# A change to a kernel

A Trainium2 kernel in raw Bass. Each change is traced through the code before it is run; then its result is given, and at the end why.

## The inputs

From the reference program:

~~~python
kernel_name = 'mk_macaron_d2_jaxref_r8_97e4b3'
~~~

The reference program's inputs, by name, type and shape:

~~~text
L0_attn_x: float32 [32, 256, 128]
L0_attn_time_decay: float32 [128]
L0_attn_time_mix_k: float32 [1, 1, 128]
L0_attn_time_mix_v: float32 [1, 1, 128]
L0_attn_time_mix_r: float32 [1, 1, 128]
L0_attn_Wk: float32 [128, 128]
L0_attn_Wv: float32 [128, 128]
L0_attn_Wr: float32 [128, 128]
L0_attn_Wo: float32 [128, 128]
L0_attn_ln_g: float32 [128]
L0_attn_ln_b: float32 [128]
L0_ffn_gate_w: float32 [128, 8]
L0_ffn_w1: float32 [8, 128, 512]
L0_ffn_w2: float32 [8, 512, 128]
L1_attn_Wq: float32 [128, 128]
L1_attn_Wk: float32 [128, 128]
L1_attn_Wv: float32 [128, 128]
L1_attn_Wo: float32 [128, 128]
L1_attn_Wig: float32 [128, 4]
L1_attn_big: float32 [4]
L1_attn_Wfg: float32 [128, 4]
L1_attn_bfg: float32 [4]
L1_attn_norm_w: float32 [4, 32]
L1_attn_Wdown: float32 [128, 128]
L1_ffn_w_gate: float32 [128, 8]
L1_ffn_w_g: float32 [8, 128, 176]
L1_ffn_w_u: float32 [8, 128, 176]
L1_ffn_w_d: float32 [8, 176, 128]
~~~

## The kernel

This version passes the check below. Parts that the changes do not touch are left out, as marked.

~~~python
import itertools
import math
from contextlib import ExitStack
import concourse.bass as bass
from concourse import mybir
F32 = mybir.dt.float32
F32R = mybir.dt.float32r
U32 = mybir.dt.uint32
I32 = mybir.dt.int32
BF16 = mybir.dt.bfloat16
ACT = mybir.ActivationFunctionType
ALU = mybir.AluOpType
AX = mybir.AxisListType
P = 128
B, T, C = 32, 256, 128
TP = T // P
# ... lines 17 to 22 left out
EP = E // 2
# ... lines 24 to 26 left out
NH, DH = 4, 32
# ... lines 28 to 68 left out
class Chain:
# ... lines 70 to 73 left out
    def link(self, eng, ins, passed=None):
        self.k += 1
        ins.then_inc(self.sem, 1)
        if passed is not None:
            apart(eng, self.sem, self.base + self.b * self.per + self.k, passed)
        else:
            eng.wait_ge(self.sem, self.base + self.b * self.per + self.k)
    def end(self):
        assert self.k == self.per, (self.k, self.per)
class Memory:
    def __init__(self, nc, base):
        self.nc, self.at, self.top = nc, base, 0
    def take(self, name, shape, dtype=F32):
# ... lines 87 to 92 left out
        assert self.at <= self.nc.sbuf_usable_end, (name, self.at)
        return t
class Shared:
    def __init__(self, nc, ctx, args, out):
        self.nc, self.ctx, self.args, self.out = nc, ctx, args, out
        self.mem = Memory(nc, (nc.sbuf_base + 63) // 64 * 64)
        m = self.mem
        self.rows = m.take("X", [P, NT, ROW])
        self.X = self.rows[:, :, 0:C]
        self.ident = m.take("ident", [P, P])
# ... lines 103 to 110 left out
        self.psum = ctx.enter_context(nc.psum_tensor("banks", [P, 8, 512], F32))
        self.banks = [self.psum[:, i, :] for i in range(8)]
# ... lines 113 to 126 left out
    def constants(self, pool):
        nc = self.nc
        pool.memset(self.ident[:, :], 0.0).then_inc(self.consts, 1)
# ... lines 130 to 135 left out
        pool.affine_select(out=self.ident[:, :], in_=self.ident[:, :], compare_op=ALU.not_equal, fill=1.0,
# ... lines 137 to 139 left out
class Moments:
    def __init__(self, sh):
        mem, self.sh = sh.mem, sh
# ... lines 143 to 150 left out
        for n, kind in enumerate(LAYERS):
# ... lines 152 to 208 left out
    def rstd(self, pool, layer, k, count, b, tiles, u):
        n, ch = layer * B + b, self.chains[layer]
        sm = self.small[:, u, :, tiles]
        flat = lambda t: t[:, bass.ds(b, count), :].rearrange("p a t -> p (a t)")
# ... lines 213 to 216 left out
        pool.tensor_tensor(flat(self.nm), mean, one, ALU.mult)
        ch.link(pool, pool.tensor_scalar(sm[:, 0, :], var, 1.0, EPS_LN, ALU.mult, ALU.add))
        if LAYERS[layer] == "rwkv":
# ... lines 220 to 224 left out
            i = pool.tensor_tensor(flat(self.rs), sm[:, 1, :], sm[:, 3, :], ALU.mult)
        elif LAYERS[layer] == "mlstm":
            ch.link(pool, pool.tensor_tensor(flat(self.rs), sm[:, 0, :], half, ALU.pow))
            i = pool.tensor_tensor(flat(self.shift), flat(self.nm), flat(self.rs), ALU.mult)
        else:
            i = pool.tensor_tensor(flat(self.rs), sm[:, 0, :], half, ALU.pow)
        ch.end()
        i.then_inc(self.scaled, count)
class Normed:
    def __init__(self, sh, tag, mem, two_steps=True):
# ... lines 235 to 239 left out
        m, at = self.sh.moments, bass.ds(b - self.o, 1)
# ... lines 241 to 251 left out
    def scalar(self, act, b, u):
        act.wait_ge(self.sh.moments.scaled, self.layer * B + b + 1)
        m = self.sh.moments
        for t in range(TP):
            i = act.activation(self.xn[:, u, t, :], self.sh.X[:, TP * b + t, :], ACT.Identity,
                               scale=m.rs[:, b, t:t + 1], bias=m.shift[:, b, t:t + 1])
        i.then_inc(self.done, 1)
class Dispatch:
    NONE = 2.0
    CONSTS = 9
    def __init__(self, sh, mem, runs):
# ... lines 263 to 265 left out
        self.ones = mem.take("rt_ones", [P, P], BF16)
# ... lines 267 to 273 left out
    def constants(self, pool):
        made = self.made
        pool.memset(self.upper[:, :], 1.0).then_inc(made, 1)
        pool.memset(self.ones[:, :], 1.0).then_inc(made, 1)
        pool.memset(self.blank_row[:, :], 0.0).then_inc(made, 1)
        pool.memset(self.ones28[:, :], 1.0).then_inc(made, 1)
        pool.memset(self.sh.rows[:, :, RS + 1:], 0.0).then_inc(made, 1)
        pool.iota(self.sh.rows[:, :, META + 3].bitcast(I32), [[1, NT]], base=0, channel_multiplier=NT).then_inc(made, 1)
# ... lines 282 to 292 left out
class Top2(Layer):
# ... lines 294 to 339 left out
        self.pu, self.ph, self.py, self.px = (sh.psum[:, 0:2, :], sh.psum[:, 2:4, :]), bk[4], bk[5:7], bk[7]
# ... lines 341 to 362 left out
        part, link = place
        order = self.ORDERS[self.run]
        before = order[:order.index((r, part))]
# ... lines 366 to 387 left out
    def turn(self, pe, k):
        pe.wait_ge(self.sh.x_done, (self.layer - 1) * B + k + 1)
        need(pe, self.xT_done, self.o + k - 1)
        for t in range(TP):
            i = pe.transpose(self.pt[k % 2][:, t * P:(t + 1) * P], self.sh.X[:, TP * k + t, :], self.sh.ident[:, :])
# ... lines 393 to 418 left out
    def rank(self, pe, r):
# ... lines 420 to 425 left out
        for t in range(RT):
            after = self.onehot[:, u, t:t + 1, :].to_broadcast([P, RT - t, G])
            i = pe.matmul(out[:, t + 1:RT + 1, :], d.ones[:, :], after, start=False, stop=(t == RT - 1))
        i.then_inc(self.ranked, 1)
    def arrange_sums(self, pe):
# ... lines 431 to 433 left out
        pe.matmul(self.pplace[:, 1:2], d.ones[:, :], self.page_open[:, 0:1], start=True, stop=True).then_inc(self.arranged, 1)
# ... lines 435 to 437 left out
    def tensor(self, pe):
        sh, w, ident = self.sh, self.w, self.sh.ident
# ... lines 440 to 454 left out
        def turn_in(i, u):
# ... lines 456 to 458 left out
            pe.transpose(self.px[:, 0:P], self.xs[:, m, 0:C], ident[:, :]).then_inc(self.x_ready, 1)
# ... lines 460 to 465 left out
        def up(i, u):
# ... lines 467 to 470 left out
            for n, at in enumerate(pairs):
# ... lines 472 to 477 left out
        def turn_h(i, u):
            pe.wait_ge(self.h_done, self.count(i, u))
            need(pe, self.hlo_done, self.count(i, u, -1))
            for n, at in enumerate(self.CHUNKS):
                m = pe.transpose(self.ph[:, n * P:(n + 1) * P], self.h[:, u % 2, at:at + P], ident[:, :])
            m.then_inc(self.h_ready, 1)
        def down(i, u):
# ... lines 485 to 489 left out
            for n, (tile, at) in enumerate(((w.w[:, first:], a), (w.mixed, p), (w.w[:, first + 2 * C:], b))):
# ... lines 491 to 528 left out
    def up_lo(self, dve, first, last):
        sh, w = self.sh, self.w
        for e in range(first, last):
            dve.wait_ge(sh.weights_hi, w.ups_from() + e + 1)
            dve.tensor_tensor(w.up_lo[:, e, :], self.pw[e % 4][:, 0:self.UP], w.up_hi[:, e, :].bitcast(F32),
                              ALU.subtract).then_inc(sh.weights_lo, 1)
# ... lines 535 to 572 left out
    def link(self, dve, ins, place=None):
        self.k += 1
        ins.then_inc(self.route, 1)
        dve.wait_ge(self.route, self.k)
        assert place is None or self.k == self.mark(*place), (self.k, place)
# ... lines 578 to 585 left out
    def choose(self, dve, r):
        sh, d, RT, E8, G = self.sh, self.dispatch, self.RT, E, self.PAIRS
        link = lambda ins, place=None: self.link(dve, ins, place)
        by = lambda t: t.unsqueeze(2).to_broadcast([P, RT, E8])
        col = lambda c, r: sh.rows[:, r * RT:(r + 1) * RT, c]
# ... lines 591 to 601 left out
        link(dve.tensor_tensor(gap8, sc, by(tk(0)), ALU.subtract), (r, self.SCORES_READ))
        yield
        link(dve.scalar_tensor_tensor(out=key8, in0=gap8, scalar=0.0, in1=desc, op0=ALU.is_ge, op1=ALU.mult))
# ... lines 605 to 607 left out
        link(dve.scalar_tensor_tensor(out=gap8, in0=eq8, scalar=-BIG, in1=gap8, op0=ALU.mult, op1=ALU.add))
# ... lines 609 to 623 left out
        link(dve.scalar_tensor_tensor(out=tk(9), in0=tk(7), scalar=-13.0, in1=tk(7), op0=ALU.add, op1=ALU.mult))
        link(dve.scalar_tensor_tensor(out=tk(10), in0=tk(9), scalar=-0.5, in1=tk(8), op0=ALU.mult, op1=ALU.add))
# ... lines 626 to 640 left out
        link(dve.reciprocal(tk(14), tk(13)))
# ... lines 642 to 652 left out
    def page(self, dve, r):
        d, RT, G = self.dispatch, self.RT, self.PAIRS
        link = lambda ins, place=None: self.link(dve, ins, place)
# ... lines 656 to 667 left out
        link(dve.tensor_tensor(pg(3), nb1, nb0, ALU.subtract))
        link(dve.tensor_tensor_scan(pg(4), d.ones28[:, :], pg(3), 0.0, ALU.mult, ALU.add))
        dve.tensor_tensor(self.alloc[:, r + 1, :], self.alloc[:, r, :], pg(4)[:, G - 1:G], ALU.add)
        link(dve.tensor_tensor(pg(5), pg(4), pg(3), ALU.subtract))
        link(dve.tensor_scalar(pg(6), pg(5), self.alloc[:, r, :], float(P), ALU.add, ALU.mult))
        link(dve.tensor_tensor(pg(7), pg(6), pg(2), ALU.subtract))
        link(dve.tensor_tensor(pg(7), pg(7), d0, ALU.subtract))
        dve.tensor_tensor(pg(8), n0, d0, ALU.add)
        dve.tensor_tensor(pg(9), pg(2), d0, ALU.add)
        link(dve.scalar_tensor_tensor(out=pg(4), in0=pg(3), scalar=0.0, in1=pg(7), op0=ALU.is_gt, op1=ALU.mult))
        link(dve.tensor_tensor(d1, d0, pg(4), ALU.add))
        at, more = self.wide[:, 0, :, :], self.wide[:, 1, :, :]
# ... lines 680 to 686 left out
    def arrange(self, dve):
# ... lines 688 to 693 left out
        def link(ins):
            done[0] += 1
            ins.then_inc(self.arranged, 1)
            dve.wait_ge(self.arranged, done[0])
# ... lines 698 to 700 left out
        dve.scalar_tensor_tensor(out=free, in0=nb, scalar=float(P), in1=n, op0=ALU.mult, op1=ALU.subtract)
        link(dve.scalar_tensor_tensor(out=page, in0=d, scalar=1.0 / P, in1=nb, op0=ALU.mult, op1=ALU.add))
        link(dve.scalar_tensor_tensor(out=free, in0=page, scalar=col(0), in1=free, op0=ALU.is_equal, op1=ALU.mult))
# ... lines 704 to 709 left out
        link(dve.scalar_tensor_tensor(out=col(4), in0=cum, scalar=-1.0, in1=k, op0=ALU.mult, op1=ALU.add))
        link(dve.scalar_tensor_tensor(out=col(5), in0=col(4), scalar=-2.0, in1=k, op0=ALU.mult, op1=ALU.add))
        link(dve.scalar_tensor_tensor(out=col(5), in0=total, scalar=-1.0, in1=col(5), op0=ALU.mult, op1=ALU.add))
        link(dve.tensor_scalar(col(5), col(5), float(P), None, ALU.add))
        link(dve.tensor_tensor(col(6), col(5), col(3), ALU.mult))
        dve.tensor_scalar(self.page_place[:, :], sh.iota_tok[:, 0:P], col(4), col(6), ALU.subtract,
# ... lines 716 to 719 left out
        assert done[0] + 1 == self.ARRANGED * (self.run + 1), done
    def vector(self, dve):
# ... lines 722 to 730 left out
        assert self.k == self.begun(1) - 1, (self.k, self.begun(1))
        def xlo(i, u):
            dve.wait_ge(self.xhi_done, self.count(i, u))
            dve.tensor_tensor(self.xlo[:, u % 2, :], self.px[:, 0:P], self.xhi[:, u % 2, :].bitcast(F32),
                              ALU.subtract).then_inc(self.xlo_done, 1)
# ... lines 736 to 743 left out
        def hlo(i, u):
            dve.wait_ge(self.hhi_done, self.count(i, u))
            dve.tensor_tensor(self.hlo[:, u % 4, :], self.ph[:, 0:3 * P], self.hhi[:, u % 4, :].bitcast(F32),
                              ALU.subtract).then_inc(self.hlo_done, 1)
# ... lines 748 to 765 left out
    def centring(self, pool):
        if not self.run:
            apart(pool, *self.w.free, self.sh.passed)
            pool.tensor_scalar(self.w.centre[:, :], self.sh.ident[:, :], 1.0, -1.0 / C, ALU.mult, ALU.add).then_inc(self.w.gate_steps, 1)
    def send_rows(self, pool, r, first=0, last=RT):
# ... lines 771 to 773 left out
        for t in range(r * self.RT + first, r * self.RT + last):
            pool.indirect_dma_start(d.region[self.run], bass.IndirectOffsetOnAxis(ap=self.slot[:, t:t + 1], axis=0),
                                    self.sh.rows[:, t, :], None).then_inc(self.sent_last if r == self.EARLY else self.sent, 16)
# ... lines 777 to 800 left out
    def sync(self, sp):
# ... lines 802 to 827 left out
        rows = d.y[self.run].rearrange("(p n) c -> p n c", p=P)
        for c in range(XC):
            part = slice(c * NT // XC, (c + 1) * NT // XC)
            sp.dma_start(self.sh.X[:, part, :], rows[:, part, :]).then_inc(self.sh.x_loaded[c], 16)
# ... lines 832 to 867 left out
class Choice(Layer):
    GB = 4
    NGRP = B // GB
    GS = GB * CAP
    BH = B // 2
    def __init__(self, sh, tag, w, mem):
        self.sh, self.w, self.after = sh, w, None
# ... lines 875 to 898 left out
        end = mem.at
        mem.at = at
# ... lines 901 to 904 left out
        for h in range(2):
            if h:
                assert mem.at <= at + (end - at) // 2
                mem.at = at + (end - at) // 2
# ... lines 909 to 916 left out
        mem.at = max(end, mem.at)
        bk = sh.banks
        self.ph, self.py, self.pghi, self.pglo = bk[0:2], (bk[2], bk[7]), bk[3], bk[4]
# ... lines 920 to 1004 left out
    def turn_first(self, pe, b, u):
# ... lines 1006 to 1011 left out
        for t in range(TP):
            i = pe.transpose(self.pfirst(u)[:, t * P:(t + 1) * P], self.sh.X[:, bass.ds(TP * k + t, 1), :].rearrange("p a c -> p (a c)"),
                             self.sh.ident[:, :])
# ... lines 1015 to 1021 left out
    def score(self, pe, b, u):
        pe.wait_ge(self.xT_done, b + 1)
        bank = self.psc if self.ahead else self.pscore((b - self.o) // self.BH)
        for t in range(TP):
            o = bank[:, bass.ds((b - self.o) * TP * E + t * E, E)]
            i = pe.matmul(o, self.xT[:, u, t * P:(t + 1) * P], self.w.gate[:, :], start=True, stop=True)
        i.then_inc(self.scored, 1)
    def tensor(self, pe):
        sh, w, ident, GS = self.sh, self.w, self.sh.ident, self.GS
        def turn_choice(h):
            pe.wait_ge(self.soft, self.SOFT * (2 * self.run + h + 1))
            for t in range(TP):
                src = self.prob[:, h, t, :, :].rearrange("p b e -> p (b e)")
                i = pe.transpose(self.pprobT[h][:, t * P:(t + 1) * P], src, ident[:, :])
            i.then_inc(self.probT_ready, 1)
        def turn_slots(h):
            pe.wait_ge(self.twice_done, 2 * self.run + h + 1)
            for n in range(2):
                src = self.twice[h][:, n, :, :].rearrange("p a j -> p (a j)")
                i = pe.transpose(self.pslots[h][:, n * P:(n + 1) * P], src, ident[:, :])
            i.then_inc(self.slots_ready, 1)
        def gather(q, uq, gp, t, banks=None, free=0):
# ... lines 1044 to 1078 left out
        def turn(b, gp, bb):
# ... lines 1080 to 1082 left out
            for n in range(EP):
                i = pe.transpose(self.pback[:, n * P:(n + 1) * P], self.yT[:, gp, bb, n * P:(n + 1) * P], ident[:, :])
# ... lines 1085 to 1141 left out
    def scalar(self, act):
        GS = self.GS
        def gathered(q, gp, bb, banks=None):
# ... lines 1145 to 1163 left out
        def yev(g, gp, e):
# ... lines 1165 to 1168 left out
            src = self.py[e % 2][:, 0:GS].rearrange("p (b j) -> p b j", b=self.GB)
            act.activation(self.yT[:, gp, :, e * CAP:(e + 1) * CAP], src, ACT.Copy).then_inc(self.yev_done, 1)
# ... lines 1171 to 1218 left out
    def vector(self, dve):
        sh, X = self.sh, self.sh.X
        def softmax(h):
            before = self.SOFT * (2 * self.run + h)
            def link(i, k):
                i.then_inc(self.soft, 1)
                dve.wait_ge(self.soft, before + k)
# ... lines 1226 to 1233 left out
            link(dve.tensor_tensor(logit, score, by(self.max), ALU.subtract), 2)
            link(dve.tensor_tensor(logit, logit, rs.unsqueeze(2).to_broadcast([P, NT // 2, E]), ALU.mult), 4)
            link(dve.tensor_reduce(self.sum[:, h, :], logit, AX.X, ALU.add), 5)
            link(dve.reciprocal(self.max[:, h, :], self.sum[:, h, :]), 6)
# ... lines 1238 to 1263 left out
        def slots(h):
            dve.wait_ge(self.slots_ready, 2 * self.run + h + 1)
            for n, dst in enumerate((self.slot_token, self.slot_weight)):
                src = self.pslots[h][:, n * P:(n + 1) * P].rearrange("p (b n a) -> p b n a", n=EP, a=2)
                for a in range(2):
                    i = dve.tensor_copy(dst[a * CAP:(a + 1) * CAP, h * self.BH:(h + 1) * self.BH, :],
                                        src[a * CAP:(a + 1) * CAP, :, :, a])
            i.then_inc(self.slots_done, 1)
        def xlo(q, uq):
            dve.wait_ge(self.xhi_done, q + 1)
            dve.tensor_tensor(self.xlo[:, uq, :, :], self.norm.xn[:, uq, :, :], self.xhi[:, uq, :, :].bitcast(F32),
                              ALU.subtract).then_inc(self.xlo_done, 1)
# ... lines 1276 to 1281 left out
        def hlo(g, e):
            n = E * g + e
            for c in range(2):
                dve.wait_ge(self.hhi_done, 2 * n + c + 1)
                k = slice(2 * c, 2 * c + 2)
                flat = lambda t: t[:, e % 2, k, :].rearrange("p c s -> p (c s)")
                dve.tensor_tensor(flat(self.hlo), self.h[:, c, :], flat(self.hhi).bitcast(F32),
                                  ALU.subtract).then_inc(self.hlo_done, 1)
        def ylo(b, ub):
            dve.wait_ge(self.yhi_done, b + 1)
            yw = self.yw[:, ub, :].rearrange("p (n c) -> p n c", c=C)
            dve.tensor_tensor(self.yhl[:, ub, :, 1, :], yw, self.yhl[:, ub, :, 0, :].bitcast(F32), ALU.subtract).then_inc(self.ylo_done, 1)
# ... lines 1294 to 1343 left out
        assert rounds == E
# ... lines 1345 to 1418 left out
class ChoiceWeights:
# ... lines 1420 to 1431 left out
    def centring(self, pool):
        pool.wait_ge(self.sh.consts, self.sh.N_CONSTS)
        pool.tensor_scalar(self.centre[:, :], self.sh.ident[:, :], 1.0, -1.0 / C, ALU.mult, ALU.add).then_inc(self.gate_steps, 1)
    def centre_gate(self, pe, bank):
        pe.wait_ge(self.gate_in, 16)
        pe.wait_ge(self.gate_steps, 1)
        pe.matmul(bank[:, 0:E], self.centre[:, :], self.gate_raw[:, :], start=True, stop=True).then_inc(self.gate_steps, 1)
        pe.wait_ge(self.gate_steps, 3)
    def keep_gate(self, act, bank):
        act.wait_ge(self.gate_steps, 2)
        act.activation(self.gate[:, :], bank[:, 0:E], ACT.Copy).then_inc(self.gate_steps, 1)
    def sync(self, sp):
        self.split.sync(sp)
class Rwkv(Layer):
# ... lines 1446 to 1455 left out
        self.before = f("w_before", [P, 3, C])
# ... lines 1457 to 1492 left out
    def tensor_parts(self, pe):
        sh, ident = self.sh, self.sh.ident
        def turn(b, u):
# ... lines 1496 to 1499 left out
            for t in range(TP):
                i = pe.transpose(self.px[:, t * P:(t + 1) * P], self.norm.xn[:, u, t, :], ident[:, :])
            i.then_inc(self.xT_ready, 1)
        def project(b, u):
# ... lines 1504 to 1506 left out
            for n, (o, done) in enumerate(((self.pkv[u][:, 0:T], None), (self.pkv[u][:, T:2 * T], self.kv_done),
# ... lines 1508 to 1533 left out
    def early_scalar(self, act, n):
        x1, step = self.scalar_parts(act)
        if n == 0:
            act.wait_ge(self.w_in, 32)
            act.preload_act_table_set("natural_log_exp_and_others")
# ... lines 1539 to 1547 left out
    def scalar_parts(self, act):
        def x1(b, u):
            act.wait_ge(self.xT_ready, b + 1)
            need(act, self.r_done, b - 1)
            act.activation(self.x1[:, u, 1:T + 1], self.px[:, 0:T], ACT.Identity, scale=self.cols[:, 4:5],
                           bias=self.cols[:, 5:6]).then_inc(self.x1_done, 1)
# ... lines 1554 to 1560 left out
        def inverse(b, u):
            act.wait_ge(self.under_done, b + 1)
            need(act, self.z_done, b - 1)
            act.activation(self.over[:, u, :], self.under[:, u, :], ACT.Ln, scale=-1.0).then_inc(self.ln_done, 1)
# ... lines 1565 to 1616 left out
            dve.wait_ge(self.out_done, b + 1)
            x = X[:, bass.ds(TP * b, TP), :]
            dve.tensor_tensor(x, x, self.po[u][:, 0:TP * C].rearrange("p (t c) -> p t c", t=TP), ALU.add).then_inc(sh.x_done, 1)
        def step(s, u):
            if inside(s):
                scan_num(s, u)
                divisor(s, u)
            if inside(s - 1):
                first_quotient(s - 1, 1 - u)
            if inside(s - 2):
                update(s - 2, u)
            if inside(s - 1):
                quotient(s - 1, 1 - u)
            sh.moments.stats_of(dve, self.layer + 1, s - 2, u)
            sh.moments.gather_of(dve, self.layer + 1, s - 2, u)
        step(0, 0)
        self.steps(dve, step)
    def early_gpsimd(self, pool, n, free):
        norm, step = self.gpsimd_parts(pool)
        if n == 0:
            apart(pool, *free, self.sh.passed)
            norm(0, 0)
        if n == 2:
            norm(1, 1)
        if n == 4:
            norm(2, 0)
    def gpsimd(self, pool):
        _, step = self.gpsimd_parts(pool)
        self.steps(pool, step)
    def gpsimd_parts(self, pool):
        def er1(b, u):
            apart(pool, self.under_done, b - 1, self.sh.passed)
            apart(pool, self.er_done, b + 1, self.sh.passed)
            pool.tensor_scalar(self.er1[:, u, :], self.er[:, u, :], -1.0, -1.0, ALU.mult, ALU.add).then_inc(self.er1_done, 1)
        def norm(b, u):
            self.norm.gpsimd(pool, b, u, lambda: apart(pool, self.xT_ready, b - 1, self.sh.passed))
        def step(s, u):
            if isinstance(s, int) and s == 1:
                er1(0, 0)
                er1(1, 1)
                norm(3, 1)
                self.sh.moments.scale(pool, self.layer, B - 1, 1)
                return
            if inside(s + 2):
                norm(s + 2, u)
            if inside(s):
                er1(s, u)
            self.scale_next(pool, s - 3, 1 - u)
        return norm, step
class Mlstm(Layer):
# ... lines 1667 to 1673 stand in the diff
        self.norm = Normed(sh, tag, mem, two_steps=False)
        f = lambda n, s, d=F32: mem.take(f"{tag}_{n}", s, d)
        self.xT = f("xT", [P, B, T])
        self.dead_end = mem.at
        sh.moments.shift = f("norm_shift", [P, B, TP])
        self.wq, self.wk, self.wd0, self.wd = f("wq", [P, C]), f("wk", [P, C]), f("wdown_in", [P, C]), f("wdown", [P, C + E])
        self.wdT = f("wdown_turned", [P, C])
        self.score = f("gate_scores", [P, NT, E])
        self.rstd_inverse = f("rstd_inverse", [P, NT])
        self.wvo = f("wvo", [P, 2 * C])
        self.wgate = f("wgate", [P, 2 * NH + E])
        self.bias = f("gate_bias", [P, 2 * NH])
        self.nw = f("norm_w", [P, 1])
        self.ones = f("ones", [P, 1])
        self.aT = f("aT", [P, TP, B * NH])
        self.emT = f("emT", [P, TP, B * NH])
        at = mem.at
# ... lines 1691 to 1714 stand in the diff
        self.w_in, self.setup = sh.layer_in, sh.layer_setup
        self.xT_ready, self.xT_done, self.scored = s("xT_ready"), s("xT_done"), s("scored")
        self.gates, self.table_done = s("gate_steps"), s("gate_tables_done")
        self.rows_ready, self.rows = s("rows_ready"), s("row_steps")
        self.run_stored, self.cols_ready, self.cols_done = s("run_stored"), s("cols_ready"), s("cols_done")
        self.row_in = sh.row_in
        self.qk_ready, self.vo_ready, self.qk_done, self.vo_done = s("qk_ready"), s("vo_ready"), s("qk_done"), s("vo_done")
        self.s_done, self.d_done, self.masked, self.ct_done = s("s_done"), s("d_done"), s("d_masked"), s("ct_done")
        self.av_done, self.avc_done = s("av_done"), s("avc_done")
        self.head = Chain(s("head_steps"), 5)
        self.hsum, self.mean_done = s("head_sum_done"), s("head_mean_done")
        self.cen_done, self.sq_done, self.var_done = s("cen_done"), s("sq_done"), s("var_done")
        self.rstd = Chain(s("head_rstd_steps"), 2)
        self.hn_done, self.hg_done, self.hT_ready, self.hT_done, self.out_done = (
            s("hn_done"), s("hg_done"), s("hT_ready"), s("hT_done"), s("out_done"))
        self.run_dram = sh.nc.dram_tensor(f"{tag}_run", [B, NH * T], F32).ap()
    def steps(self, step):
        for s in range(B + 5):
            step(s, s % 2)
    LOADS = ("ml_wq", "ml_wk", "ml_wvo", "ml_wdown", "ml_wgate", "ml_norm_w")
    WEIGHTS_IN = 16 * (len(LOADS) + 1 + Rwkv.LOADED)
    def load_weights(self, sp):
        a = self.sh.args
        for dst, n in zip((self.wq, self.wk, self.wvo, self.wd0, self.wgate[:, 0:2 * NH], self.nw), self.LOADS):
            sp.dma_start(dst[:, :], a[n]).then_inc(self.w_in, 16)
        sp.dma_start(self.bias[:, :], a["ml_bias"].to_broadcast([P, 2 * NH])).then_inc(self.w_in, 16)
    def sync(self, sp):
        sp.wait_ge(self.rows, 4)
# ... lines 1743 to 1749 stand in the diff
            sp.dma_start(dst, self.run_dram[bass.ds(b, 1), :].to_broadcast([P, NH * T])).then_inc(self.row_in[u], 16)
        pipeline(sp, row, 0, B - 1, 2, B - 3)
    def tensor(self, pe):
        sh, ident = self.sh, self.sh.ident
        def turn_first(b, u):
            pe.wait_ge(self.norm.done, b + 1)
            need(pe, self.xT_done, b - 1)
            for t in range(TP):
                i = pe.transpose(self.ps[u][:, t * P:(t + 1) * P], self.norm.xn[:, u, t, :], ident[:, :])
            i.then_inc(self.xT_ready, 1)
        def score(b, u):
            if inside(b + 1):
                turn_first(b + 1, 1 - u)
            pe.wait_ge(self.xT_done, b + 1)
            for t in range(TP):
# ... lines 1765 to 1786 stand in the diff
            pe.matmul(self.pq[:, 0:T], self.wq[:, :], self.xT[:, b, :], start=True, stop=True)
            pe.matmul(self.pq[:, T:2 * T], self.wk[:, :], self.xT[:, b, :], start=True, stop=True).then_inc(self.qk_ready, 1)
        def project_vo(b):
            need(pe, self.vo_done, b)
            for t in range(TP):
                i = pe.matmul(self.pvo[:, t * 2 * C:(t + 1) * 2 * C], self.xT[:, b, t * P:(t + 1) * P], self.wvo[:, :],
                              start=True, stop=True)
            i.then_inc(self.vo_ready, 1)
        def scores(b, u):
            pe.wait_ge(self.qk_done, b + 1)
            need(pe, self.ct_done, NH * b)
            rows = [slice(DH * h, DH * h + DH) for h in range(NH)]
            for h, k in enumerate(rows):
                pe.matmul(self.ps[h][:, 0:T], self.ks[k, u, 0:P], self.qs[k, u, :], start=True, stop=True)
            for h, k in enumerate(rows):
                pe.matmul(self.ps[h][:, T:T + P], self.ks[k, u, P:T], self.qs[k, u, P:T], start=True,
                          stop=True).then_inc(self.s_done, 1)
        def attend(b, u, h):
            if h == 0:
                need(pe, self.avc_done, b)
                pe.wait_ge(self.vo_done, b + 1)
            pe.wait_ge(self.ct_done, NH * b + h + 1)
            o = [self.pav[:, (t * NH + h) * (DH + 1):(t * NH + h + 1) * (DH + 1)] for t in range(TP)]
            c = self.ct[:, u, h, :]
            pe.matmul(o[0], c[:, 0:P], self.vx[:, u, 0, h, :], start=True, stop=True)
            pe.matmul(o[1], c[:, P:T], self.vx[:, u, 0, h, :], start=True, stop=False)
            i = pe.matmul(o[1], c[:, T:T + P], self.vx[:, u, 1, h, :], start=False, stop=True)
            if h == NH - 1:
                i.then_inc(self.av_done, 1)
        def turn_back(b, u):
            pe.wait_ge(self.hg_done, b + 1)
            need(pe, sh.x_done, self.x0 + b)
            for t in range(TP):
                i = pe.transpose(self.pm[:, t * P:(t + 1) * P], self.hg[:, u, t, :], ident[:, :])
            i.then_inc(self.hT_ready, 1)
        def out(b, u):
            pe.wait_ge(self.hT_done, b + 1)
            for t in range(TP):
                i = pe.matmul(self.pm[:, t * (C + E):(t + 1) * (C + E)], self.hT[:, u, t * P:(t + 1) * P], self.wd[:, :],
                              start=True, stop=True)
            i.then_inc(self.out_done, 1)
        def step(s, u):
            if inside(s):
                scores(s, u)
            if inside(s - 4):
                out(s - 4, u)
            if inside(s + 1):
                project_qk(s + 1)
                project_vo(s + 1)
            if inside(s):
                for h in range(NH):
                    attend(s, u, h)
            if s == B:
                self.after.rank(pe, 0)
            if inside(s - 3):
                turn_back(s - 3, 1 - u)
            if s == B + 1:
                self.after.rank(pe, 1)
            if s == B + 3:
                self.after.rank(pe, 2)
        pe.wait_ge(sh.consts, sh.N_CONSTS)
        turn_first(0, 0)
        pe.wait_ge(self.w_in, self.WEIGHTS_IN)
# ... lines 1850 to 1861 stand in the diff
            act.wait_ge(self.xT_ready, b + 1)
            act.activation(self.xT[:, b, :], self.ps[u][:, 0:T], ACT.Copy).then_inc(self.xT_done, 1)
        def qk(b, u):
            act.wait_ge(self.qk_ready, b + 1)
            need(act, self.s_done, NH * (b - 1))
            act.activation(self.qs[:, u, :], self.pq[:, 0:T], ACT.Copy, scale=float(DH) ** -0.5)
            act.activation(self.ks[:, u, :], self.pq[:, T:2 * T], ACT.Copy).then_inc(self.qk_done, 1)
        def vo(b, u):
            act.wait_ge(self.vo_ready, b + 1)
            need(act, self.av_done, b - 1)
            need(act, self.hg_done, b - self.THR + 1)
            src = self.pvo[:, :].rearrange("p (t n) -> p t n", t=TP)
            act.activation(self.vx[:, u, :, :, 0:DH], src[:, :, 0:C].rearrange("p t (h d) -> p t h d", h=NH), ACT.Copy)
            act.activation(self.th[:, b % self.THR, :, :], src[:, :, C:2 * C], ACT.Tanh, scale=0.5).then_inc(self.vo_done, 1)
        def decay(b, u):
            act.wait_ge(self.row_in[u], self.ROWS_BEFORE + 8 * (b - u) + 16)
            need(act, self.ct_done, NH * (b - 1))
            for h in range(NH):
                n = NH * b + h
                act.activation(self.logd[:, u, h, 0:T], self.run_row[:, u, h, :], ACT.Exp, bias=self.aT[:, 0, n:n + 1])
                i = act.activation(self.logd[:, u, h, T:], self.run_row[:, u, h, P:T], ACT.Exp, bias=self.aT[:, 1, n:n + 1])
            i.then_inc(self.d_done, 1)
        def avc(b, u):
            act.wait_ge(self.av_done, b + 1)
            need(act, self.head.sem, 5 * (b - 1))
            n = TP * NH * (DH + 1)
            act.activation(self.av[:, u, :, :].rearrange("p a d -> p (a d)"), self.pav[:, 0:n], ACT.Copy).then_inc(self.avc_done, 1)
        def square(b, u):
            act.wait_ge(self.cen_done, b + 1)
            need(act, self.var_done, b - 1)
            act.activation(self.sq[:, u, :, :], self.d[:, u, :, :], ACT.Square).then_inc(self.sq_done, 1)
        def hT(b, u):
            act.wait_ge(self.hT_ready, b + 1)
            need(act, self.out_done, b - 1)
            act.activation(self.hT[:, u, :], self.pm[:, 0:T], ACT.Copy).then_inc(self.hT_done, 1)
        def step(s, u):
            if inside(s + 1):
                qk(s + 1, 1 - u)
                vo(s + 1, 1 - u)
            if inside(s + 2):
                decay(s + 2, u)
            for r, first in enumerate(self.ROUTED):
                if s == first + 5:
                    self.after.gate_exp(act, r)
            if inside(s - 3):
                hT(s - 3, 1 - u)
            if inside(s - 1):
                square(s - 1, 1 - u)
            if inside(s):
                avc(s, u)
            if s == B + 1:
                self.after.gate_exp(act, 2)
        self.norm.scalar(act, 0, 0)
        self.norm.scalar(act, 1, 1)
        for b in range(B):
            xT(b, b % 2)
            if inside(b + 2):
# ... lines 1919 to 1940 stand in the diff
            k = [0]
            def link(ins):
                k[0] += 1
                ins.then_inc(self.gates, 1)
                dve.wait_ge(self.gates, k[0])
            dve.wait_ge(self.scored, B)
            wide = self.bias[:, :].unsqueeze(1).to_broadcast([P, NT, 2 * NH])
            first = sh.psum[:, 4:6, :].rearrange("p t (b g) -> p (t b) g", g=self.FIRST)
            link(dve.tensor_tensor(self.raw[:, :, :], first[:, :, 0:2 * NH], wide, ALU.add))
            for t in range(TP):
                by_row = lambda x: x.rearrange("p (b t) e -> p b t e", t=TP)[:, :, t, :]
                inverse = self.rstd_inverse[:, :].rearrange("p (b t) -> p b t", t=TP)[:, :, t]
                dve.tensor_tensor(by_row(self.score[:, :, :]), first[:, t * B:(t + 1) * B, 2 * NH:],
                                  inverse.unsqueeze(2).to_broadcast([P, B, E]), ALU.mult)
            dve.wait_ge(self.table_done, 1)
            by = lambda t: t[:, :, :].rearrange("p t (b h) -> p (t b) h", h=NH)
# ... lines 1957 to 1978 stand in the diff
            def link(ins):
                k[0] += 1
                ins.then_inc(self.rows, 1)
# ... lines 1982 to 1998 stand in the diff
            for h in range(NH):
                dve.wait_ge(self.s_done, NH * b + h + 1)
                dve.tensor_tensor(self.ct[:, u, h, :], self.ps[h][:, 0:self.TRI], self.logd[:, u, h, :],
                                  ALU.mult).then_inc(self.ct_done, 1)
        def heads(b, u):
            ch, n8 = self.head, self.n8
            ch.begin(b)
            dve.wait_ge(self.avc_done, b + 1)
            total = self.av[:, u, :, DH]
            wide = lambda t: t.unsqueeze(2).to_broadcast([P, TP * NH, DH])
            by = lambda t: t[:, u, :, :].rearrange("p t (h d) -> p (t h) d", d=DH)
            ch.link(dve, dve.scalar_tensor_tensor(out=n8[:, u, 0, :], in0=total, scalar=-1.0, in1=total, op0=ALU.mult, op1=ALU.max))
            em = self.emT[:, :, bass.ds(NH * b, NH)]
            two = lambda t: t.rearrange("p (t h) -> p t h", t=TP)
            ch.link(dve, dve.tensor_tensor(two(n8[:, u, 1, :]), two(n8[:, u, 0, :]), em, ALU.max))
            ch.link(dve, dve.tensor_scalar(n8[:, u, 0, :], n8[:, u, 1, :], EPS_HEAD, None, ALU.add))
            ch.link(dve, dve.reciprocal(n8[:, u, 1, :], n8[:, u, 0, :]))
            need(dve, self.cen_done, b - 1)
            ch.link(dve, dve.tensor_tensor(by(self.hv), self.av[:, u, :, 0:DH], wide(n8[:, u, 1, :]), ALU.mult))
            ch.end()
            dve.tensor_reduce(n8[:, u, 2, :], by(self.hv), AX.X, ALU.add).then_inc(self.hsum, 1)
        def variance(b, u):
            dve.wait_ge(self.sq_done, b + 1)
            dve.tensor_reduce(self.n8[:, u, 3, :], self.sq[:, u, :, :].rearrange("p t (h d) -> p (t h) d", d=DH),
                              AX.X, ALU.add).then_inc(self.var_done, 1)
        def gate_out(b, u):
            dve.wait_ge(self.hn_done, b + 1)
            need(dve, self.hT_ready, b - 1)
            flat = lambda t: t[:, u, :, :].rearrange("p t c -> p (t c)")
            dve.scalar_tensor_tensor(out=flat(self.hg), in0=self.th[:, b % self.THR, :, :].rearrange("p t c -> p (t c)"), scalar=1.0, in1=flat(self.hn), op0=ALU.add,
                                     op1=ALU.mult).then_inc(self.hg_done, 1)
        def update(b):
            dve.wait_ge(self.out_done, b + 1)
            x, score = X[:, TP * b:TP * b + TP, :], self.score[:, TP * b:TP * b + TP, :]
            out = self.pm[:, 0:TP * (C + E)].rearrange("p (t c) -> p t c", t=TP)
            dve.tensor_tensor(score, score, out[:, :, C:], ALU.add)
            dve.tensor_tensor(x, x, out[:, :, 0:C], ALU.add).then_inc(sh.x_done, 1)
        def step(s, u):
            if inside(s):
                weights(s, u)
            if inside(s - 4):
                update(s - 4)
            if inside(s - 3):
                gate_out(s - 3, 1 - u)
            if inside(s - 1):
                heads(s - 1, 1 - u)
            if inside(s - 2):
                variance(s - 2, u)
            if inside(s - 4):
                self.moments_next(dve, s - 4, u)
            if s == self.ROUTED[0] - 1:
                self.after.first_counts(dve)
            for r, first in enumerate(self.ROUTED):
                if s == first:
                    self.choosing = self.after.choose(dve, r)
                if first <= s < first + self.after.CHUNKED:
                    next(self.choosing, None)
            if s == B:
                self.after.page(dve, 0)
            if s == B + 1:
                self.after.page(dve, 1)
                self.after.choose_whole(dve, 2)
            if s == B + 3:
                self.after.page(dve, 2)
        def gate_weights(b):
            if b == 0:
                dve.wait_ge(self.w_in, self.WEIGHTS_IN)
                dve.tensor_copy(self.wgate[:, 2 * NH:], self.after.w.gate[:, :]).then_inc(self.setup, 1)
        dve.wait_ge(sh.consts, sh.N_CONSTS)
# ... lines 2068 to 2073 stand in the diff
        gate_math()
        row_math()
        self.steps(step)
    def gpsimd(self, pool):
        sh = self.sh
        def causal(b, u):
            apart(pool, self.d_done, b + 1, sh.passed)
            for at in (0, T):
                d = self.logd[:, u, :, at:at + P]
                i = pool.affine_select(out=d, in_=d, compare_op=ALU.is_ge, fill=0.0, base=0, pattern=[[0, NH], [1, P]],
                                       channel_multiplier=-1)
            i.then_inc(self.masked, 1)
        by = lambda t, u: t[:, u, :, :].rearrange("p t (h d) -> p (t h) d", d=DH)
        wide = lambda t: t.unsqueeze(2).to_broadcast([P, TP * NH, DH])
        def centre(b, u):
            n8 = self.n8
            apart(pool, self.hsum, b + 1, sh.passed)
            apart(pool, self.hn_done, b - 1, sh.passed)
            pool.tensor_scalar(n8[:, u, 4, :], n8[:, u, 2, :], -1.0 / DH, 0.0, ALU.mult, ALU.add).then_inc(self.mean_done, 1)
            pool.wait_ge(self.mean_done, b + 1)
            pool.tensor_tensor(by(self.d, u), by(self.hv, u), wide(n8[:, u, 4, :]), ALU.add).then_inc(self.cen_done, 1)
        def scale(b, u):
            n8, ch = self.n8, self.rstd
            ch.begin(b)
            apart(pool, self.var_done, b + 1, sh.passed)
            ch.link(pool, pool.tensor_scalar(n8[:, u, 4, :], n8[:, u, 3, :], 1.0 / DH, EPS_HEAD, ALU.mult, ALU.add))
            ch.link(pool, pool.tensor_tensor(n8[:, u, 5, :], n8[:, u, 4, :], sh.mhalf[:, 0:TP * NH], ALU.pow))
            ch.end()
            need(pool, self.hg_done, b - 1)
            pool.tensor_tensor(by(self.hn, u), by(self.d, u), wide(n8[:, u, 5, :]), ALU.mult).then_inc(self.hn_done, 1)
        def step(s, u):
            if inside(s + 1):
                causal(s + 1, 1 - u)
            if inside(s - 1):
                centre(s - 1, 1 - u)
            if inside(s - 2):
                scale(s - 2, u)
            if inside(s - 5):
                self.scale_next(pool, s - 5, 1 - u)
            if s == B:
                self.after.send_rows(pool, 0)
            if s == B + 1:
                self.after.send_rows(pool, 1, 0, 8)
            if s == B + 2:
                self.after.send_rows(pool, 1, 8)
        sh.start(pool, self.x0)
        causal(0, 0)
        self.steps(step)
class Split:
    def __init__(self, sh, tag, parts, stage_mem, loads=0, splits=0, pieces=1, places=None, free=None):
        self.sh, self.parts, self.loads, self.splits = sh, parts, loads, splits
# ... lines 2125 to 2152 left out
    def rest_piece(self, eng, i):
        hi, lo, st = self.piece(i)
        eng.wait_ge(self.hi, self.splits + i + 1)
        eng.tensor_tensor(lo, st, hi.bitcast(F32), ALU.subtract).then_inc(self.lo, 1)
# ... lines 2157 to 2170 left out
def build(nc, args, out):
    with ExitStack() as ctx:
        sh = Shared(nc, ctx, args, out)
        mem = sh.mem
# ... lines 2175 to 2180 left out
        for n, kind in enumerate(LAYERS):
# ... lines 2182 to 2189 left out
            elif kind == "top2":
# ... lines 2191 to 2199 left out
                assert layer.big <= before.dead_end and mem.at <= before.dead_end
                half = before.gathered_at + 4 * E * C
                assert half + 4 * E * C <= before.stage_at
                w.split = Split(sh, "t2", w.parts, mem, len(choice_w.parts) + 1, choice_w.split.steps,
                                places=(before.gathered_at, half, before.hidden_at), free=(None, None, w.idle))
                assert mem.at <= before.hidden_end
# ... lines 2206 to 2208 left out
            elif kind == "mlstm":
# ... lines 2210 to 2212 left out
                assert first["top2"].big <= layer.dead_end
# ... lines 2214 to 2307 left out
~~~

## The check

Each version is built for the chip and then run in the instruction-level simulator with its race detector on. The run must end, and the outputs must be finite and agree with the reference within bounds. A version can fail by a data race, a semaphore race, a deadlock, NaN or inf, wrong values, a read of memory that it has not written, or a refusal by the build. The simulator fills memory that was never written with NaN and refuses most reads of bytes that still belong to an earlier tile.

## Change 1, to the kernel above

~~~diff
--- before.py
+++ after.py
@@ -1667,7 +1667,6 @@
     TRI = T + P
     ROUTED = 12, 22
     ROWS_BEFORE = 8 * B * LAYERS.count("choice")
-    SERIES = 8
     THR = 5
     def __init__(self, sh, tag, mem):
         self.sh, self.after = sh, None
@@ -1691,24 +1690,24 @@
         g = lambda n, s, d=F32: mem.take(f"{tag}_g_{n}", s, d)
         self.raw = g("raw", [P, NT, 2 * NH])
         self.cap = g("capped", [P, NT, 2 * NH])
-        self.g_ig, self.g_fg, self.g_abs, self.g_e, self.g_s, self.g_s2, self.g_acc, self.g_acc2, self.g_lf, self.g_neg = (
-            g(n, [P, TP, B * NH]) for n in ("ig", "fg", "abs", "e", "s", "s2", "acc", "acc2", "lf", "neg"))
+        self.g_ig, self.g_fg, self.g_abs, self.g_e, self.g_ln, self.g_lf, self.g_neg = (
+            g(n, [P, TP, B * NH]) for n in ("ig", "fg", "abs", "e", "ln", "lf", "neg"))
         self.r_cum, self.r_a, self.r_run, self.r_negrun, self.r_m, self.r_em = (
             g("row_" + n, [P, T]) for n in ("cum", "a", "run", "negrun", "m", "em"))
         end = mem.at
         mem.at = at
+        self.ct = f("weights", [P, 2, NH, self.TRI])
+        self.hv, self.d, self.sq, self.hn, self.hg = (f(n, [P, 2, TP, C]) for n in ("hv", "d", "sq", "hn", "hg"))
+        assert end <= mem.at
         self.run_row = f("run_row", [P, 2, NH, T])
         self.qs = f("q", [P, 2, T])
         self.ks = f("k", [P, 2, T])
         self.vx = f("v", [P, 2, TP, NH, DH + 1])
         self.th = f("o_tanh", [P, self.THR, TP, C])
         self.logd = f("log_decay", [P, 2, NH, self.TRI])
-        self.ct = f("weights", [P, 2, NH, self.TRI])
         self.av = f("av", [P, 2, TP * NH, DH + 1])
         self.n8 = f("n8", [P, 2, 6, TP * NH])
-        self.hv, self.d, self.sq, self.hn, self.hg = (f(n, [P, 2, TP, C]) for n in ("hv", "d", "sq", "hn", "hg"))
         self.hT = f("hT", [P, 2, T])
-        mem.at = max(end, mem.at)
         bk = sh.banks
         self.ps, self.pq, self.pvo, self.pav, self.pm = bk[0:4], bk[4], bk[5], bk[6], bk[7]
         s = lambda n: sh.sem(f"{tag}_{n}")
@@ -1743,7 +1742,6 @@
         dst = self.run_dram.rearrange("b (h t) -> (b h) t", h=NH)
         sp.dma_start(dst, self.r_negrun[:, :]).then_inc(self.run_stored, 16)
         sp.wait_ge(self.run_stored, 16)
-        sp.wait_ge(self.cols_done, 1)
         def row(b, u):
             need(sp, self.d_done, b - 1)
             dst = self.run_row[:, u, :, :].rearrange("p h t -> p (h t)")
@@ -1765,22 +1763,21 @@
                 o = self.sh.banks[4 + t][:, b * self.FIRST:(b + 1) * self.FIRST]
                 i = pe.matmul(o, self.xT[:, b, t * P:(t + 1) * P], self.wgate[:, :], start=True, stop=True)
             i.then_inc(self.scored, 1)
-        def fold_gate():
+        def turn_down():
             pe.wait_ge(self.setup, 2 + Rwkv.SETUP)
             pe.transpose(self.pav[:, 0:C], self.wd[:, 0:C], ident[:, :]).then_inc(self.setup, 1)
+        def fold_gate():
             pe.wait_ge(self.setup, 4 + Rwkv.SETUP)
             pe.matmul(self.pav[:, C:C + E], self.wdT[:, :], self.wgate[:, 2 * NH:], start=True, stop=True).then_inc(self.setup, 1)
         def turn_gates():
             pe.wait_ge(self.gates, self.GATE_STEPS)
             for n, src in enumerate((self.g_lf, self.g_ig)):
                 for t in range(TP):
-                    i = pe.transpose(self.pvo[:, (TP * n + t) * P:(TP * n + t + 1) * P], src[:, t, :], ident[:, :])
+                    i = pe.transpose(self.pm[:, (TP * n + t) * P:(TP * n + t + 1) * P], src[:, t, :], ident[:, :])
             i.then_inc(self.rows_ready, 1)
-            pe.wait_ge(self.rows, 3)
-            pe.wait_ge(self.table_done, 3)
-            for n, src in enumerate((self.r_a, self.r_em)):
-                for t in range(TP):
-                    i = pe.transpose(self.pav[:, (TP * n + t) * P:(TP * n + t + 1) * P], src[:, t * P:(t + 1) * P], ident[:, :])
+        def turn_row(n, src):
+            for t in range(TP):
+                i = pe.transpose(self.pav[:, (TP * n + t) * P:(TP * n + t + 1) * P], src[:, t * P:(t + 1) * P], ident[:, :])
             i.then_inc(self.cols_ready, 1)
         def project_qk(b):
             need(pe, self.qk_done, b)
@@ -1850,12 +1847,17 @@
         pe.wait_ge(self.setup, 1 + Rwkv.SETUP)
         for b in range(B):
             score(b, b % 2)
+        turn_down()
+        pe.wait_ge(self.gates, self.BANKS_READ)
+        project_qk(0)
+        turn_gates()
         fold_gate()
-        turn_gates()
+        project_vo(0)
         pe.wait_ge(self.setup, 6 + Rwkv.SETUP)
-        pe.wait_ge(self.cols_done, 1)
-        project_qk(0)
-        project_vo(0)
+        pe.wait_ge(self.rows, 2)
+        turn_row(0, self.r_a)
+        pe.wait_ge(self.table_done, 4)
+        turn_row(1, self.r_em)
         self.steps(step)
     def scalar(self, act):
         def xT(b, u):
@@ -1919,22 +1921,27 @@
                 self.norm.scalar(act, b + 2, b % 2)
         act.wait_ge(self.gates, 1)
         act.activation(self.cap[:, :, :], self.raw[:, :, :], ACT.Tanh, scale=1.0 / CAPG).then_inc(self.table_done, 1)
+        act.preload_act_table_set("natural_log_exp_and_others")
         act.wait_ge(self.gates, 4)
         act.activation(self.g_e[:, :, :], self.g_abs[:, :, :], ACT.Exp, scale=-1.0).then_inc(self.table_done, 1)
+        act.wait_ge(self.table_done, 2)
+        act.activation(self.g_ln[:, :, :], self.g_e[:, :, :], ACT.Ln, bias=self.ones[:, 0:1]).then_inc(self.table_done, 1)
+        act.preload_act_table_set("exp_and_others")
         act.wait_ge(self.setup, 3 + Rwkv.SETUP)
         act.activation(self.wdT[:, :], self.pav[:, 0:C], ACT.Copy).then_inc(self.setup, 1)
+        qk(0, 0)
         act.wait_ge(self.setup, 5 + Rwkv.SETUP)
         act.activation(self.wd[:, C:], self.pav[:, C:C + E], ACT.Copy).then_inc(self.setup, 1)
+        vo(0, 0)
         act.wait_ge(self.rows, 5)
         act.activation(self.r_em[:, :], self.r_m[:, :], ACT.Exp, scale=-1.0).then_inc(self.table_done, 1)
         act.wait_ge(self.cols_done, 1)
-        qk(0, 0)
-        vo(0, 0)
         decay(0, 0)
         decay(1, 1)
         self.steps(step)
     FIRST = 2 * NH + E
-    GATE_STEPS = 1 + 3 + 4 + SERIES + 1 + 1
+    BANKS_READ = 1 + 1
+    GATE_STEPS = 1 + 3 + 1
     def vector(self, dve):
         sh, X = self.sh, self.sh.X
         def gate_math():
@@ -1957,22 +1964,11 @@
             link(dve.tensor_scalar(by(self.g_ig), self.cap[:, :, 0:NH], CAPG, None, ALU.mult))
             link(dve.tensor_scalar(by(self.g_fg), self.cap[:, :, NH:2 * NH], CAPG, None, ALU.mult))
             flat = lambda t: t[:, :, :].rearrange("p t n -> p (t n)")
-            fg, e, s, s2, acc, acc2 = (flat(t) for t in (self.g_fg, self.g_e, self.g_s, self.g_s2, self.g_acc, self.g_acc2))
+            fg = flat(self.g_fg)
             link(dve.scalar_tensor_tensor(out=flat(self.g_abs), in0=fg, scalar=-1.0, in1=fg, op0=ALU.mult, op1=ALU.max))
-            dve.wait_ge(self.table_done, 2)
-            dve.tensor_scalar(flat(self.g_neg), fg, 0.0, None, ALU.min)
-            link(dve.tensor_scalar(acc, e, 2.0, None, ALU.add))
-            link(dve.reciprocal(acc2, acc))
-            link(dve.tensor_tensor(s, e, acc2, ALU.mult))
-            link(dve.tensor_tensor(s2, s, s, ALU.mult))
-            n = self.SERIES
-            a, b = acc, acc2
-            link(dve.tensor_scalar(a, s2, 1.0 / (2 * n + 1), None, ALU.mult))
-            for j in range(n - 1, 0, -1):
-                link(dve.scalar_tensor_tensor(out=b, in0=a, scalar=1.0 / (2 * j + 1), in1=s2, op0=ALU.add, op1=ALU.mult))
-                a, b = b, a
-            link(dve.scalar_tensor_tensor(out=b, in0=a, scalar=1.0, in1=s, op0=ALU.add, op1=ALU.mult))
-            link(dve.scalar_tensor_tensor(out=flat(self.g_lf), in0=b, scalar=-2.0, in1=flat(self.g_neg), op0=ALU.mult, op1=ALU.add))
+            dve.wait_ge(self.table_done, 3)
+            link(dve.scalar_tensor_tensor(out=flat(self.g_lf), in0=fg, scalar=0.0, in1=flat(self.g_ln), op0=ALU.min,
+                                          op1=ALU.subtract))
             assert k[0] == self.GATE_STEPS, k
         def row_math():
             k = [0]
@@ -1982,17 +1978,17 @@
                 dve.wait_ge(self.rows, k[0])
             dve.wait_ge(self.rows_ready, 1)
             ones = self.ones[:, 0:1].to_broadcast([P, T])
-            link(dve.tensor_tensor_scan(self.r_cum[:, :], ones, self.pvo[:, 0:T], 0.0, ALU.mult, ALU.add))
-            link(dve.tensor_tensor(self.r_a[:, :], self.pvo[:, T:2 * T], self.r_cum[:, :], ALU.subtract))
+            link(dve.tensor_tensor_scan(self.r_cum[:, :], ones, self.pm[:, 0:T], 0.0, ALU.mult, ALU.add))
+            link(dve.tensor_tensor(self.r_a[:, :], self.pm[:, T:2 * T], self.r_cum[:, :], ALU.subtract))
             link(dve.tensor_tensor_scan(self.r_run[:, :], self.r_a[:, :], self.r_a[:, :], -3.0e38, ALU.max, ALU.max))
             link(dve.tensor_scalar(self.r_negrun[:, :], self.r_run[:, :], -1.0, None, ALU.mult))
             link(dve.tensor_tensor(self.r_m[:, :], self.r_cum[:, :], self.r_run[:, :], ALU.add))
             dve.wait_ge(self.cols_ready, 1)
             flat = lambda t: t[:, :, :].rearrange("p t n -> p (t n)")
-            dve.tensor_copy(flat(self.aT), self.pav[:, 0:T])
-            dve.tensor_copy(flat(self.emT), self.pav[:, T:2 * T])
-            dve.wait_ge(self.run_stored, 16)
-            dve.memset(self.vx[:, :, :, :, DH:DH + 1], 1.0).then_inc(self.cols_done, 1)
+            dve.tensor_copy(flat(self.aT), self.pav[:, 0:T]).then_inc(self.cols_done, 1)
+            dve.wait_ge(self.cols_ready, 2)
+            dve.tensor_copy(flat(self.emT), self.pav[:, T:2 * T]).then_inc(self.cols_done, 1)
+            dve.wait_ge(self.cols_done, 2)
         def weights(b, u):
             dve.wait_ge(self.masked, b + 1)
             need(dve, self.av_done, b - 1)
@@ -2068,6 +2064,7 @@
         for c in range(XC):
             sh.moments.moments_loaded(dve, self.layer, c, gate_weights)
         dve.memset(self.ones[:, :], 1.0)
+        dve.memset(self.vx[:, :, :, :, DH:DH + 1], 1.0)
         dve.tensor_scalar(self.wd[:, 0:C], self.wd0[:, :], self.nw[:, 0:1], 0.5, ALU.mult, ALU.mult).then_inc(self.setup, 1)
         dve.wait_ge(sh.moments.scaled, self.layer * B + B)
         dve.reciprocal(self.rstd_inverse[:, :], sh.moments.rs[:, :, :].rearrange("p b t -> p (b t)"))
~~~

### Trace

1. The diff, in order.
 - `SERIES` is removed.
 - Gate temporaries become seven (`g_ln` is new). `ct`, `hv`, `d`, `sq`, `hn`, `hg` move over them, and `run_row`, `qs`, `ks`, `vx`, `th`, `logd` move behind.
 - `sync` loses its wait on `cols_done`.
 - PE: `fold_gate` is split in two, the gate transposes go to `pm` (bank 7), and the row transposes split into `turn_row(0)` and `turn_row(1)` in `pav` (bank 6). `project_qk(0)` (bank 4) and `project_vo(0)` (bank 5) move earlier.
 - ACT: `Ln` and two table preloads are added, and `qk(0,0)` and `vo(0,0)` move earlier.
 - DVE: the series is replaced by one instruction, row math reads `pm`, the `cols_done` increments change, the `run_stored` wait goes, and the `vx` ones memset moves to the start.

2. Space, in floats from `at`. The temporaries are raw 512 + cap 512 + 7·256 + 6·256 = 4352. The new front part is ct 3072 + 5·512 = 5632, so `assert end <= mem.at` holds. The same final tensors are summed as before (14720), and the old temporaries (5120) were below that. No growth.

3. Which bytes overlap now? `ct` 0..3071 covers raw through `r_cum`. `hv` 3072..3583 covers `r_a` and `r_run`. `d` 3584..4095 covers `r_negrun` and `r_m`. `sq` 4096..4607 covers `r_em`. `run_row`, `qs`, `ks`, `vx` and `th` begin at 5632 or later, clear of all temporaries. So `qk(0,0)`, `vo(0,0)` and the row DMAs do not touch gate data.

4. Does the missing `run_stored` wait on DVE expose `r_negrun`? SP waits `run_stored` 16, then loads `run_row`. ACT's `decay` waits `row_in`, `d_done` goes to Pool's `causal`, `masked` goes to DVE's `weights`, and Pool writes `d` only after `hsum`. That chain orders the store's read before the overwrite. `hv` follows `cols_ready` 1. `sq` follows `cen_done`, which lies behind DVE's wait for `cols_ready` 2. Ordered.

5. Early `vx` memset. It comes after all `moments_loaded` calls, beside the existing `ones` memset, and the following `wd` instruction increments `setup`. The Trainium skill calls the Vector queue strict FIFO. ACT later writes only columns 0:DH, after waits on gate steps from DVE. Column DH is therefore filled before `attend`. What the earlier layer held at this new offset is in lines left out.

6. Gate steps. `raw` makes `gates` 1, ig 2, fg 3, abs 4, lf 5, and `GATE_STEPS` = 5 agrees. `table_done` goes tanh 1, exp 2, ln 3, `r_em` 4. DVE waits 3 before `g_lf`, and PE waits 4 before `r_em`. The formula min(fg,0) − ln(1+exp(−|fg|)) is log-sigmoid. `ones` is written well before ACT uses it as bias. The set `natural_log_exp_and_others` holds both functions, and `exp_and_others` holds the later tanh and exp, by the Trainium skill's ScalarE LUT page. `g_neg` is allocated and never read.

7. Banks 4 and 5 at `BANKS_READ` = 2. DVE issues raw (gates 1), the two `by_row` reads of banks 4 and 5, then ig (gates 2). Those reads sit ahead of the second increment on the FIFO engine, so `project_qk(0)` in bank 4 starts behind them. `project_vo(0)` is later still. The early evacuation on ACT waits `qk_ready` and `vo_ready`. Closed.

8. Deadlock? PE: `turn_down` needs setup 2 (DVE), then gates 2 needs only tanh. `turn_gates` needs gates 5, which needs ln, and ACT issues ln before its wait for setup 3. `fold_gate` needs setup 4, already supplied by ACT. ACT's `qk(0,0)` needs `qk_ready` 1, sent before `turn_gates`. `vo(0,0)` needs `project_vo(0)`, after `fold_gate`. DVE rows 1 and 2 need `rows_ready`; PE's wait rows 2 is met. ACT rows 5 gives table 4. DVE's `cols_ready` 2 follows. No cycle.

9. Bank 7: PE writes columns 0..511 in `turn_gates`; DVE reads them at rows 1 and 2. The next writer of `pm` is `turn_back(0)`, which waits `hg_done` from DVE. Ordered.

10. Bank 6 early part: `turn_down` writes 0:C, ACT reads it and raises setup to 4, `fold_gate` waits 4 and writes C:C+E, ACT reads it and raises 6, and PE waits 6 before `turn_row(0)`. Every reader of the bank is followed by a wait before the next PE write.

11. Bank 6 late part: `turn_row(0, self.r_a)` writes columns 0:255 and makes `cols_ready` 1. DVE, after rows 5, runs `dve.tensor_copy(flat(self.aT), self.pav[:, 0:T])`, reading bank 6, and then increments `cols_done` to 1. PE's next lines are `pe.wait_ge(self.table_done, 4)` and `turn_row(1, self.r_em)`, writing columns 256:511, which is the same 2 KiB bank on the same partitions. Is the DVE copy ordered before that write? `table_done` 4 comes from ACT after `rows` 5. `rows` 5 is raised by the `r_m` instruction, issued before the `aT` copy. Nothing on ACT before that exponential waits `cols_done`; its wait for 1 stands after it. PE itself waits no `cols_done`. So after rows 5 two branches run free: DVE's copy, and ACT's exponential followed by PE's transposes.

12. Does disjointness of columns save it? The Trainium skill's PSUM page says the hazard goes by bank and 32-partition quadrant, with disjoint columns still colliding for a TensorE write against a VectorE read. Before the change both transposes preceded one `cols_ready` increment, so no such overlap existed. In time, the copy of 256 elements from PSUM costs (120+256)/0.96 ≈ 390 ns, and ACT's exponential costs about (224+256)/1.2 = 400 ns before PE can start. The copy may usually end just ahead, but only by timing.

13. Remaining: `decay(0,0)` reads `aT` after `cols_done` 1, right. `emT` is used on DVE after `cols_done` 2. `cols_done` has a single incrementing engine.

14. Weighing: dataflow, values, space and waits hold on the printed lines. The one fault is step 11, an unordered PE write and DVE read in bank 6. A detector that judges by ordering and by bank reports it; one that needs actual time overlap or common bytes might not. The forecast is a PSUM bank conflict, reported as a data race.

Verdict before the run: it fails with a data race (chance of passing: 35 in 100).

### Result

The version failed with a data race.

~~~text
PsumBankConflict: PSUM bank conflict (core 0): PE WRITE(banks) and the earlier DVE READ(banks) both use PSUM bank 6, partitions 0-31, and nothing orders them: the earlier instruction is DVE instruction #2679 and engine PE is only synchronized with DVE instructions through #2678.
Prior Instruction I-34142 : DVE TensorCopy wait:S[mlstm_cols_ready]>=1 out=[dt.float32@mlstm_aT_178_set:[[256, 128], [1, 256]]] in=[dt.float32@banks_set+3072:[[4096, 128], [1, 256]]]  update:S[mlstm_cols_done]++1
Current Instruction I-14714 :  PE Matmult wait:S[mlstm_gate_tables_done]>=4 out=[dt.float32@banks_set+3328:[[4096, 128], [1, 128]]] in=[dt.float32@ident_50_set:[[128, 128], [1, 128]], dt.float32@mlstm_g_row_em_194_set:[[256, 128], [1, 128]]] start_tensor_calc=True stop_tensor_calc=True is_transpose=True tile_size=(128, 128) tile_position=(0, 0) 
~~~

## Trying a fix

Step 11 already found it. The earlier DVE TensorCopy #2679 reads `banks_set+3072`, the `aT` columns of bank 6; the current PE Matmult, waiting only `mlstm_gate_tables_done` 4, writes `banks_set+3328`, ordered through #2678. PE must wait for that copy's `cols_done` increment.

~~~diff
--- before.py
+++ after.py
@@ -1858,4 +1858,5 @@
         turn_row(0, self.r_a)
         pe.wait_ge(self.table_done, 4)
+        pe.wait_ge(self.cols_done, 1)
         turn_row(1, self.r_em)
         self.steps(step)
~~~

The `aT` copy itself raises `cols_done` to 1, so PE writes bank 6 after the read. That copy needs only `rows` 5 and `cols_ready` 1, both supplied before the new wait, so no cycle forms. The second `cols_done` increment follows `cols_ready` 2 and thus PE's wait. No space or count changes. The remaining risk is a hidden fault, likely the early `vx` memset over an earlier layer's bytes, which rests on left-out lines. Chance of passing: 80 in 100.

The patched version passed the check.

The pass confirms that an order through `cols_done` 1 clears the report with no deadlock or second fault; the patched version was not run on a chip. It cures the fault, keeps the split, and gives up the overlap of the `aT` copy with the `r_em` transposes. Moving ACT's `act.wait_ge(self.cols_done, 1)` ahead of its `r_em` exponential would also order them, holding that exponential back too. The forecast's `vx` doubt, a guess at left-out lines, did not appear.

## Why change 1 failed

The deciding rule, from the Trainium skill's PSUM page, is that two engines on one bank and quadrant need an order even at disjoint columns. Before the change all four transposes came ahead of one `cols_ready` increment, so both DVE copies followed every write.

By that page a chip would be harmed whenever the two overlap in time: `PSUM_COLLISION` and wrong read data. Whether they overlap there is not run.

The trace in hindsight. Step 11 decided it, and step 12 supplied the bank rule.

One wording is false: step 8 says setup 4 is "already supplied by ACT". No printed wait orders that ACT copy before PE reaches `fold_gate`; the wait for 4 itself enforces it, and the no-cycle finding stands.

Step 5 left the earlier owner of the moved `vx` bytes to left-out lines. The patched version keeps that memset, the layout and the early projections, so their doubts are settled for the check. Step 14's doubt whether the detector judges by ordering and by bank is settled: it does.

To carry over. When one PE phase writing a PSUM bank is split so that another engine reads the first part early, check that the second write waits for that read, by bank and quadrant, even where the columns are disjoint.
